# A change to a kernel

A Trainium2 kernel in Tile for eight cores. Each change is traced through the code before it is run; then its result is given, and at the end why.

## The inputs

From the reference program:

~~~python
kernel_name = 'mk_seq_postln_d1_jaxref_r4_9f0d09'
~~~

The reference program's inputs, by name, type and shape, before any split over the cores:

~~~text
L0_attn_query: bfloat16 [16, 512, 256]
L0_attn_wq: bfloat16 [256, 256]
L0_attn_wk: bfloat16 [256, 256]
L0_attn_wv: bfloat16 [256, 256]
L0_attn_wo: bfloat16 [256, 256]
L0_attn_Aq: bfloat16 [256, 8]
L0_attn_Bq: bfloat16 [8, 256]
L0_attn_Av: bfloat16 [256, 8]
L0_attn_Bv: bfloat16 [8, 256]
L0_ffn_W_exp: bfloat16 [256, 1024]
L0_ffn_b_exp: bfloat16 [1024]
L0_ffn_up_weights: bfloat16 [10, 512, 2, 2]
L0_ffn_up_bias: bfloat16 [1024]
L0_ffn_down_weights: bfloat16 [10, 512, 2, 2]
L0_ffn_W_con: bfloat16 [1024, 256]
L0_ffn_b_con: bfloat16 [256]
L0_ffn_down_bias: bfloat16 [256]
~~~

## The kernel

This version passes the check below.

~~~python
import math
import numpy as np
import ml_dtypes
from concourse import mybir
import concourse.bass as bass
from concourse import replica_groups as rg
from concourse.libnrt import PhysicalAddress
A = mybir.ActivationFunctionType
O = mybir.AluOpType
X = mybir.AxisListType.X
BF = mybir.dt.bfloat16
F32 = mybir.dt.float32
POOL = mybir.EngineType.Pool
SP = mybir.EngineType.SP
NB, T, D, H, DH, DHID = 2, 512, 256, 16, 16, 1024
EPS = 1e-5
bf16 = ml_dtypes.bfloat16
def input_shard_spec():
    return {"L0_attn_query": (("core_a", "core_b", "hbm"), None, None)}
def _target(arm, r):
    want = arm.logical - arm.logical % 8 + r
    return PhysicalAddress.from_phys(rg.logical_to_physical_core_id(want))
def _rope_tables():
    pos = np.arange(T, dtype=np.float32)
    i = np.arange(0, DH, 2, dtype=np.float32) / DH
    th = pos[:, None] / (np.float32(10000.0) ** i[None, :])
    sin, cos = np.sin(th).T, np.cos(th).T
    cos16 = np.repeat(cos, 2, axis=0)
    sin16 = np.repeat(sin, 2, axis=0)
    sin16[0::2] *= -1.0
    q = np.concatenate([cos16, sin16], 0)
    q = np.tile(q, (4, 1))
    return (
        q.astype(np.float32),
        np.tile(cos16, (8, 1)).astype(np.float32),
        np.tile(sin16, (8, 1)).astype(np.float32),
    )
def _sel_tables():
    fwd = np.zeros((16, 5, 2, 32), np.float32)
    bwd = np.zeros((16, 5, 2, 32), np.float32)
    for m in range(5):
        for x in range(32):
            fwd[x >> (m + 1), m, (x >> m) & 1, x] = 1.0
            bwd[x & ((1 << m) - 1), m, (x >> m) & 1, x] = 1.0
    return np.concatenate([fwd.reshape(16, -1), bwd.reshape(16, -1)], 1).astype(bf16)
def kernel(tc, ins, outs):
    nc = tc.nc
    import contextlib
    with contextlib.ExitStack() as st:
        _body(tc, nc, st, ins, outs[0])
def _body(tc, nc, st, ins, out):
    v, s, g, pe, sy = nc.vector, nc.scalar, nc.gpsimd, nc.tensor, nc.sync
    cst = st.enter_context(tc.sbuf_pool(name="cst", bufs=1))
    wk2 = st.enter_context(tc.sbuf_pool(name="wk2", bufs=2))
    wk4 = st.enter_context(tc.sbuf_pool(name="wk4", bufs=4))
    psc = st.enter_context(tc.psum_pool(name="psc", bufs=2))
    psg = st.enter_context(tc.psum_pool(name="psg", bufs=2))
    ppv = st.enter_context(tc.psum_pool(name="ppv", bufs=2))
    x = ins["L0_attn_query"]
    st.enter_context(nc.allow_non_contiguous_dma("small strided loads"))
    st.enter_context(nc.allow_low_precision("bf16 matmul operands"))
    xt = cst.tile([128, 8, D], BF, name="xt")
    xv = x.rearrange("b (j p) d -> p (b j) d", p=128)
    ident = cst.tile([128, 128], BF, name="ident")
    idd = nc.inline_tensor(np.eye(128).astype(bf16), name="c_ident")
    qtab, kcos, ksin = _rope_tables()
    d_qt = nc.inline_tensor(qtab, name="c_qtab")
    d_kc = nc.inline_tensor(kcos, name="c_kcos")
    d_ks = nc.inline_tensor(ksin, name="c_ksin")
    d_sel = nc.inline_tensor(_sel_tables(), name="c_sel")
    def wload(eng, key, name):
        t = cst.tile([128, 2, D], BF, name=name)
        eng.dma_start(out=t[:], in_=ins[key].rearrange("(k p) n -> p k n", p=128))
        return t
    sy.dma_start(out=ident[:], in_=idd[:, :])
    sy.dma_start(out=xt[:, 0:4, :], in_=xv[:, 0:4, :])
    wq = wload(s, "L0_attn_wq", "wq")
    aqv = cst.tile([128, 2, 2, 8], BF, name="aqv")
    bqv = cst.tile([8, 2, D], BF, name="bqv")
    for n, (a, b) in enumerate((("L0_attn_Aq", "L0_attn_Bq"), ("L0_attn_Av", "L0_attn_Bv"))):
        s.dma_start(out=aqv[:, n], in_=ins[a].rearrange("(k p) r -> p k r", p=128))
        s.dma_start(out=bqv[:, n], in_=ins[b][:, :])
    wkk = wload(s, "L0_attn_wk", "wkk")
    tq = cst.tile([128, T], F32, name="tq")
    sy.dma_start(out=tq[:], in_=d_qt[:, :])
    tkc = cst.tile([128, T], F32, name="tkc")
    tks = cst.tile([128, T], F32, name="tks")
    sy.dma_start(out=tkc[:], in_=d_kc[:, :])
    s.dma_start(out=tks[:], in_=d_ks[:, :])
    wv = wload(sy, "L0_attn_wv", "wv")
    wo = wload(sy, "L0_attn_wo", "wo")
    sy.dma_start(out=xt[:, 4:8, :], in_=xv[:, 4:8, :])
    wexp = cst.tile([128, 2, DHID], BF, name="wexp")
    sy.dma_start(out=wexp[:], in_=ins["L0_ffn_W_exp"].rearrange("(k p) n -> p k n", p=128))
    sel = cst.tile([16, 2, 5, 2, 32], BF, name="sel")
    sy.dma_start(out=sel[:].rearrange("p a b c d -> p (a b c d)"), in_=d_sel[:, :])
    wcon = cst.tile([128, 8, D], BF, name="wcon")
    wcv = ins["L0_ffn_W_con"].rearrange("(hi g l) d -> l hi g d", hi=32, g=8, l=4)
    for l in range(4):
        sy.dma_start(out=wcon[32 * l : 32 * l + 32], in_=wcv[l])
    bdat = [cst.tile([16, 31 * 128], BF, name=f"bdat{q}") for q in range(4)]
    def dslot(q, m):
        n = (1 << m) if q < 2 else (1 << (4 - m))
        order = range(5) if q < 2 else range(4, -1, -1)
        off = 0
        for mm in order:
            if mm == m:
                break
            off += (1 << mm) if q < 2 else (1 << (4 - mm))
        rows = (1 << (4 - m)) if q < 2 else (1 << m)
        return bdat[q][0:rows, off * 128 : (off + n) * 128].rearrange(
            "p (j b o i) -> p j b o i", j=n, b=32, o=2, i=2
        )
    uw, dw = ins["L0_ffn_up_weights"], ins["L0_ffn_down_weights"]
    for q in range(4):
        w = uw if q < 2 else dw
        for m in range(5):
            dst = dslot(q, m)
            if q % 2 == 1:
                src = w[5 + m].rearrange("(n j b) o i -> n j b o i", n=1 << (4 - m), j=1 << m, b=32)
            else:
                src = w[m].rearrange("(b n j) o i -> n j b o i", b=32, n=1 << (4 - m), j=1 << m)
            if q < 2:
                if q == 0:
                    for j in range(1 << m):
                        sy.dma_start(out=dst[:, j], in_=src[:, j])
                else:
                    sy.dma_start(out=dst.rearrange("p j b o i -> p (j b o i)"), in_=src.rearrange("n j b o i -> n (j b o i)"))
            else:
                srcp = src.rearrange("n j b o i -> j n b o i")
                if q == 2:
                    for j in range(1 << (4 - m)):
                        sy.dma_start(out=dst[:, j], in_=srcp[:, j])
                else:
                    sy.dma_start(
                        out=dst.rearrange("p j b o i -> p j (b o i)"), in_=srcp.rearrange("j n b o i -> j n (b o i)")
                    )
    bexp = cst.tile([128, 8], BF, name="bexp")
    sy.dma_start(out=bexp[:], in_=ins["L0_ffn_b_exp"].rearrange("(t p) -> p t", p=128))
    upb = cst.tile([1, DHID], BF, name="upb")
    sy.dma_start(out=upb[:], in_=ins["L0_ffn_up_bias"].rearrange("(a n) -> a n", a=1))
    obias = cst.tile([2, D], BF, name="obias")
    sy.dma_start(out=obias[0:1, :], in_=ins["L0_ffn_b_con"].rearrange("(a n) -> a n", a=1))
    sy.dma_start(out=obias[1:2, :], in_=ins["L0_ffn_down_bias"].rearrange("(a n) -> a n", a=1))
    ipad = cst.tile([128, 2, D], BF, name="ipad")
    g.memset(ipad[:], 0.0)
    onesr = cst.tile([2, 128], BF, name="onesr")
    g.memset(onesr[:], 1.0)
    neghalf = cst.tile([128, 1], F32, name="neghalf")
    g.memset(neghalf[:], -0.5)
    va = cst.tile([128, 8, H, DH + 1], BF, name="va")
    g.memset(va[:].rearrange("p a h e -> p (a h e)"), 1.0)
    for k in range(2):
        g.tensor_copy(ipad[:, k, 128 * k : 128 * k + 128], ident[:])
    bd = []
    for q in range(4):
        t = cst.tile([128, 8, 128], BF, name=f"bd{q}")
        g.memset(t[:].rearrange("p a b -> p (a b)"), 0.0)
        bd.append(t)
    pA = psg.tile([128, 1024], BF, name="pg")
    for n in range(2):
        for k in range(2):
            pe.transpose(pA[0:8, (2 * n + k) * 128 : (2 * n + k) * 128 + 128], aqv[:, n, k, :], ident[:])
    aT = cst.tile([8, 2, D], BF, name="aT")
    v.tensor_scalar(aT[:].rearrange("p a b -> p (a b)"), pA[0:8, 0:512], 4.0, None, O.mult)
    wqA = cst.tile([128, 2, H, 2, DH], BF, name="wqA")
    pW = psg.tile([128, 2, D], F32, name="pg")
    for k in range(2):
        pe.matmul(pW[:, k, :], aT[:, 0, 128 * k : 128 * k + 128], bqv[:, 0, :], start=True, stop=True)
    v.tensor_tensor(
        wqA[:, :, :, 0, :], pW[:].rearrange("p k (h d) -> p k h d", h=H), wq[:].rearrange("p k (h d) -> p k h d", h=H), O.add
    )
    def swap(eng, dst, src):
        for a in range(2):
            eng.tensor_copy(dst[a], src[1 - a])
    for k in range(2):
        sv = wqA[:, k, :, 0, :].rearrange("p h (i two) -> p h i two", two=2)
        dv = wqA[:, k, :, 1, :].rearrange("p h (i two) -> p h i two", two=2)
        swap(g, [dv[:, :, :, 0], dv[:, :, :, 1]], [sv[:, :, :, 0], sv[:, :, :, 1]])
    wkJ = cst.tile([128, 2, D], BF, name="wkJ")
    sv = wkk[:].rearrange("p k (n two) -> p (k n) two", two=2)
    dv = wkJ[:].rearrange("p k (n two) -> p (k n) two", two=2)
    swap(v, [dv[:, :, 0], dv[:, :, 1]], [sv[:, :, 0], sv[:, :, 1]])
    wve = cst.tile([128, 2, D], BF, name="wve")
    pW2 = psg.tile([128, 2, D], F32, name="pg")
    for k in range(2):
        pe.matmul(pW2[:, k, :], aT[:, 1, 128 * k : 128 * k + 128], bqv[:, 1, :], start=True, stop=True)
    v.tensor_tensor(wve[:], pW2[:], wv[:], O.add)
    xT = [cst.tile([128, 2, T], BF, name=f"xT{b}") for b in range(NB)]
    qT = [cst.tile([128, 4, T], BF, name=f"qT{b}") for b in range(NB)]
    kT = [cst.tile([128, 4, T], BF, name=f"kT{b}") for b in range(NB)]
    kd = [cst.tile([128, 2, T], BF, name=f"kd{b}") for b in range(NB)]
    def proj(b):
        px = psg.tile([128, 2, T], BF, name="pg")
        for i in range(4):
            for k in range(2):
                pe.transpose(px[:, k, 128 * i : 128 * i + 128], xt[:, 4 * b + i, 128 * k : 128 * k + 128], ident[:])
        v.tensor_copy(xT[b][:, 0], px[:, 0])
        s.copy(xT[b][:, 1], px[:, 1])
        for ht in range(2):
            pk = psg.tile([128, T], F32, name="pg")
            for k in range(2):
                pe.matmul(pk[:], wkk[:, k, 128 * ht : 128 * ht + 128], xT[b][:, k, :], start=k == 0, stop=k == 1)
            pj = psg.tile([128, T], F32, name="pg")
            for k in range(2):
                pe.matmul(pj[:], wkJ[:, k, 128 * ht : 128 * ht + 128], xT[b][:, k, :], start=k == 0, stop=k == 1)
            t1 = wk2.tile([128, T], BF, name="t1")
            t2 = wk2.tile([128, T], BF, name="t2")
            v.tensor_tensor(t1[:], pk[:], tkc[:], O.mult)
            v.tensor_tensor(t2[:], pj[:], tks[:], O.mult)
            v.tensor_tensor(kd[b][:, ht, :], t1[:], t2[:], O.add)
            for hh in range(8):
                h = 8 * ht + hh
                for c in range(2):
                    p0 = 32 * (h % 4) + 16 * c
                    sy.dma_start(out=kT[b][p0 : p0 + 16, h // 4, :], in_=kd[b][16 * hh : 16 * hh + 16, ht, :])
        for t4 in range(4):
            pq = psg.tile([128, T], F32, name="pg")
            for k in range(2):
                pe.matmul(
                    pq[:],
                    wqA[:, k, 4 * t4 : 4 * t4 + 4].rearrange("p h c d -> p (h c d)"),
                    xT[b][:, k, :],
                    start=k == 0,
                    stop=k == 1,
                )
            v.tensor_tensor(qT[b][:, t4, :], pq[:], tq[:], O.mult)
        for ip in range(2):
            pv_ = psg.tile([128, 2, D], F32, name="pg")
            for e in range(2):
                i = 2 * ip + e
                for k in range(2):
                    pe.matmul(pv_[:, e, :], xT[b][:, k, 128 * i : 128 * i + 128], wve[:, k, :], start=k == 0, stop=k == 1)
            v.tensor_copy(
                va[:, 4 * b + 2 * ip : 4 * b + 2 * ip + 2, :, 0:DH], pv_[:].rearrange("p e (h d) -> p e h d", h=H)
            )
    den = cst.tile([128, 8, H], F32, name="den")
    x1T = [cst.tile([128, 2, T], BF, name=f"x1T{b}") for b in range(NB)]
    def layernorm(ps, dst):
        stt = wk4.tile([128, 6], F32, name="stt")
        v.bn_stats(stt[:], ps)
        mv = wk4.tile([128, 2], F32, name="mv")
        v.bn_aggr(mv[:], stt[:])
        ve = wk4.tile([128, 1], F32, name="ve")
        g.tensor_scalar(ve[:], mv[:, 1:2], EPS, None, O.add)
        rs = wk4.tile([128, 1], F32, name="rs")
        g.tensor_tensor(rs[:], ve[:], neghalf[:], O.pow)
        v.tensor_scalar(dst, ps, mv[:, 0:1], rs[:], O.subtract, O.mult)
    def attn_tile(b, i):
        tt = 4 * b + i
        w = 128 * (i + 1)
        pvt = ppv.tile([128, H, DH + 1], F32, name="pv")
        nt4 = {0: 4, 1: 2, 2: 1, 3: 1}[i]
        for u in range(2 * 4 // nt4):
            rg0, t0 = 2 * (u % 2), nt4 * (u // 2)
            sc = psc.tile([128, 2, 512], F32, name="sc")
            for n in range(nt4):
                for j in range(i + 1):
                    for e in range(2):
                        r = 32 * (rg0 + e)
                        pe.matmul(
                            sc[:, e, n * w + 128 * j : n * w + 128 * j + 128],
                            kT[b][r : r + 32, t0 + n, 128 * j : 128 * j + 128],
                            qT[b][r : r + 32, t0 + n, 128 * i : 128 * i + 128],
                            start=True,
                            stop=True,
                            tile_position=(r, 0),
                        )
            pt = wk4.tile([128, 2, nt4, i + 1, 128], BF, name=f"pt{i}", tag="pt")
            s.activation(
                pt[:].rearrange("p e n j q -> p e (n j q)"), sc[:, :, 0 : nt4 * w], A.Exp, scale=0.25
            )
            dg = pt[:, :, :, i, :]
            g.affine_select(dg, dg, [[0, 2], [0, nt4], [1, 128]], O.is_ge, 0.0, base=0, channel_multiplier=-1)
            for n in range(nt4):
                for e in range(2):
                    h = 4 * (t0 + n) + rg0 + e
                    for j in range(i + 1):
                        pe.matmul(pvt[:, h, :], pt[:, e, n, j, :], va[:, 4 * b + j, h, :], start=j == 0, stop=j == i)
        v.tensor_copy(den[:, tt, :], pvt[:, :, DH])
        rec = wk2.tile([128, H], F32, name="rec")
        v.reciprocal(rec[:], den[:, tt, :])
        at = wk2.tile([128, H, DH], BF, name="at")
        v.tensor_tensor(at[:], pvt[:, :, 0:DH], rec[:].unsqueeze(2).to_broadcast([128, H, DH]), O.mult)
        pT = psg.tile([128, 2, 128], BF, name="pg")
        for k in range(2):
            pe.transpose(pT[:, k, :], at[:].rearrange("p h d -> p (h d)")[:, 128 * k : 128 * k + 128], ident[:])
        aTt = wk2.tile([128, 2, 128], BF, name="aTt")
        v.tensor_copy(aTt[:], pT[:])
        po = psg.tile([128, D], F32, name="pg")
        for k in range(2):
            pe.matmul(po[:], aTt[:, k, :], wo[:, k, :], start=k == 0, stop=False)
        for k in range(2):
            pe.matmul(po[:], xT[b][:, k, 128 * i : 128 * i + 128], ipad[:, k, :], start=False, stop=k == 1)
        x1 = wk2.tile([128, D], BF, name="x1")
        layernorm(po[:], x1[:])
        pT2 = psg.tile([128, 2, 128], BF, name="pg")
        for k in range(2):
            pe.transpose(pT2[:, k, :], x1[:, 128 * k : 128 * k + 128], ident[:])
        v.tensor_copy(x1T[b][:, :, 128 * i : 128 * i + 128], pT2[:])
    W1 = cst.tile([128, 2, DHID], BF, name="W1")
    W2 = cst.tile([128, 8, D], BF, name="W2")
    b1 = cst.tile([128, 8], F32, name="b1")
    def fold():
        pb = cst.tile([128, 32, 32], BF, name="pb")
        prev = {}
        for step in range(5):
            n = 1 << step
            pf = psc.tile([128, 2, 512], F32, name="sc")
            for q in range(4):
                m = step if q < 2 else 4 - step
                rows = 16 >> step
                rows = (1 << (4 - m)) if q < 2 else (1 << m)
                dat = dslot(q, m)
                for half in range((n + 7) // 8):
                    j0, j1 = 8 * half, min(8 * half + 8, n)
                    for z in range(2):
                        src = dat[:, j0:j1, :, :, z] if q < 2 else dat[:, j0:j1, :, z, :]
                        pe.matmul(
                            pf[32 * q : 32 * q + 32, half, 0 : (j1 - j0) * 64].rearrange(
                                "p (j b z) -> p j b z", j=j1 - j0, b=32
                            ),
                            sel[0:rows, q // 2, m, z, :],
                            src,
                            start=z == 0,
                            stop=z == 1,
                            tile_position=(0, 32 * q),
                        )
            pfv = pf[:].rearrange("p e n -> p (e n)")[:, 0 : n * 64].rearrange("p (j b z) -> p j b z", j=n, b=32)
            cur = cst.tile([128, 32, 2 * n], F32, name=f"prod{step}") if step < 4 else pb
            for d in range(2):
                ps_ = slice(64 * d, 64 * d + 64)
                if step == 0:
                    v.tensor_copy(cur[ps_], pfv[ps_, 0])
                    continue
                for z in range(2):
                    if d == 0:
                        o = cur[ps_, :, z * n : z * n + n]
                    else:
                        o = cur[ps_].rearrange("p b (j z) -> p b j z", z=2)[:, :, :, z]
                    v.tensor_tensor(o, prev[0][ps_], pfv[ps_, :, :, z].rearrange("p j b -> p b j"), O.mult)
            prev[0] = cur
        for q in range(4):
            for l in range(4):
                sy.dma_start(
                    out=bd[q][32 * l : 32 * l + 32, :, 32 * l : 32 * l + 32],
                    in_=pb[32 * q : 32 * q + 32].rearrange("p (t l) c -> p l t c", l=4)[:, l],
                )
        weT = cst.tile([128, 8, D + 1], BF, name="weT", tag="f0")
        v.tensor_copy(weT[:, :, D], bexp[:])
        for t2 in range(2):
            pt_ = psg.tile([128, 4, D], BF, name="pg")
            for t in range(4):
                for k in range(2):
                    pe.transpose(
                        pt_[:, t, 128 * k : 128 * k + 128], wexp[:, k, 128 * (4 * t2 + t) : 128 * (4 * t2 + t) + 128], ident[:]
                    )
            v.tensor_copy(weT[:, 4 * t2 : 4 * t2 + 4, 0:D], pt_[:])
        yT = cst.tile([128, 8, D + 1], BF, name="yT", tag="f1")
        for t in range(8):
            py = psg.tile([128, D + 1], F32, name="pg")
            pe.matmul(py[:], bd[0][:, t, :], weT[:, t, :], start=True, stop=True)
            v.tensor_copy(yT[:, t, :], py[:])
        yP = cst.tile([128, 8, D + 1], BF, name="yP", tag="f2")
        for a in range(4):
            for l in range(4):
                for g8 in range(8):
                    sy.dma_start(
                        out=yP[32 * l + a : 32 * l + 32 : 4, g8, :] if False else yP[bass.ds(32 * l + a, 8, 4), g8, :],
                        in_=yT[32 * a + 4 * g8 + l : 32 * a + 4 * g8 + l + 1, :, :],
                    )
        for dh in range(2):
            W1v = W1[:, dh, :].rearrange("p (hi g l) -> p g l hi", hi=32, g=8)
            for g2 in range(2):
                pw = psg.tile([128, 4, 128], F32, name="pg")
                for gg in range(4):
                    pe.matmul(
                        pw[:, gg, :], yP[:, 4 * g2 + gg, 128 * dh : 128 * dh + 128], bd[1][:, 4 * g2 + gg, :], start=True, stop=True
                    )
                v.tensor_copy(W1v[:, 4 * g2 : 4 * g2 + 4], pw[:].rearrange("p g (l hi) -> p g l hi", l=4))
        b1r = cst.tile([1, DHID], BF, name="b1r")
        b1v = b1r[:].rearrange("p (hi g l) -> p g l hi", hi=32, g=8)
        for g2 in range(2):
            pw = psg.tile([128, 4, 128], F32, name="pg")
            for gg in range(4):
                pe.matmul(pw[0:1, gg, :], yP[:, 4 * g2 + gg, D : D + 1], bd[1][:, 4 * g2 + gg, :], start=True, stop=True)
            v.tensor_copy(b1v[:, 4 * g2 : 4 * g2 + 4], pw[0:1].rearrange("p g (l hi) -> p g l hi", l=4))
        pb1 = psg.tile([128, 8], F32, name="pg")
        for t in range(8):
            pe.matmul(pb1[:, t : t + 1], b1r[:, 128 * t : 128 * t + 128], onesr[0:1, 0:1], start=True, stop=False)
            pe.matmul(pb1[:, t : t + 1], upb[:, 128 * t : 128 * t + 128], onesr[0:1, 0:1], start=False, stop=True)
        v.tensor_copy(b1[:], pb1[:])
        z_ = cst.tile([128, 8, D], BF, name="z_", tag="f0")
        for g8 in range(8):
            pz = psg.tile([128, D], F32, name="pg")
            pe.matmul(pz[:], bd[3][:, g8, :], wcon[:, g8, :], start=True, stop=True)
            v.tensor_copy(z_[:, g8, :], pz[:])
        zP = cst.tile([128, 8, D], BF, name="zP", tag="f1")
        for a in range(4):
            for l in range(4):
                for g8 in range(8):
                    sy.dma_start(
                        out=zP[32 * a + 4 * g8 + l : 32 * a + 4 * g8 + l + 1, :, :],
                        in_=z_[bass.ds(32 * l + a, 8, 4), g8, :],
                    )
        for t in range(8):
            pw = psg.tile([128, D], F32, name="pg")
            pe.matmul(pw[:], bd[2][:, t, :], zP[:, t, :], start=True, stop=True)
            v.tensor_copy(W2[:, t, :], pw[:])
    oall = cst.tile([128, 8, D], BF, name="oall")
    recv = cst.tile([128, 8, 8, D], BF, name="recv")
    def ffn(b, i0, i1):
        n = 128 * (i1 - i0)
        gT = wk2.tile([128, 8, T], BF, name="gT")
        for ht in range(8):
            ph = psg.tile([128, T], F32, name="pg")
            for k in range(2):
                pe.matmul(
                    ph[:, 0:n], W1[:, k, 128 * ht : 128 * ht + 128], x1T[b][:, k, 128 * i0 : 128 * i1], start=k == 0, stop=k == 1
                )
            s.activation(gT[:, ht, 0:n], ph[:, 0:n], A.Gelu, bias=b1[:, ht : ht + 1])
        for i in range(i0, i1):
            py = psg.tile([128, D], F32, name="pg")
            q = 128 * (i - i0)
            for ht in range(8):
                pe.matmul(py[:], gT[:, ht, q : q + 128], W2[:, ht, :], start=ht == 0, stop=False)
            for k in range(2):
                pe.matmul(py[:], x1T[b][:, k, 128 * i : 128 * i + 128], ipad[:, k, :], start=False, stop=False)
            pe.matmul(py[:], onesr[:], obias[:], start=False, stop=True)
            layernorm(py[:], oall[:, 4 * b + i, :])
    pid = sy.partition_id()
    def send(cc, h, t0, t1):
        for arm in tc.SwitchCoreId([POOL], n=128):
            me = arm.logical % 8
            pa = _target(arm, 0)
            if me != 0:
                mask = rg.get_dma_mask_from_physical(arm.pa.phys, pa.phys)
                cc.remote_dma(
                    recv[:, me, t0:t1, :],
                    oall[:, t0:t1, :],
                    remote_sem=cc.sems[h],
                    pid=pa.pnc,
                    routing_id=pa.rid,
                    dma_engine_mask=mask,
                )
            else:
                if h == 0:
                    cc.wait_entry_barrier(synchronizes=[recv[:]])
                cc.wait_inc(cc.sems[h], 3 * 16 + 4 * 8, acquire=[recv[:, :, t0:t1, :]])
        ov = out.rearrange("(r b) (j p) d -> r p (b j) d", r=8, p=128)
        with tc.If(pid == 0):
            for r in range(8):
                src = oall[:, t0:t1, :] if r == 0 else recv[:, r, t0:t1, :]
                sy.dma_start(out=ov[r][:, t0:t1, :], in_=src)
    g.memset(recv[:, :, 0, 0:1], 0.0)
    proj(0)
    for i in range(4):
        attn_tile(0, i)
    proj(1)
    fold()
    for i in range(4):
        attn_tile(1, i)
    with tc.collective(replica_groups=[list(range(8))], shared_outs=[recv[:]], sems=2) as cc:
        ffn(0, 0, 4)
        send(cc, 0, 0, 4)
        ffn(1, 0, 4)
        send(cc, 1, 4, 8)
~~~

## The check

Each version is built for the chip and then run in the instruction-level simulator with its race detector on. The run must end, and the outputs must be finite and agree with the reference within bounds. A version can fail by a data race, a semaphore race, a deadlock, NaN or inf, wrong values, a read of memory that it has not written, or a refusal by the build. The simulator fills memory that was never written with NaN and refuses most reads of bytes that still belong to an earlier tile. Tile gives a tile its slot at its first write; tiles of one tag take their slots in the order in which the code first writes them, while other ready work may be reordered; a deadlock over slots is found when the kernel is built.

## Change 1, to the kernel above

~~~diff
--- before.py
+++ after.py
@@ -28,21 +28,16 @@
     cos16 = np.repeat(cos, 2, axis=0)
     sin16 = np.repeat(sin, 2, axis=0)
     sin16[0::2] *= -1.0
-    q = np.concatenate([cos16, sin16], 0)
-    q = np.tile(q, (4, 1))
-    return (
-        q.astype(np.float32),
-        np.tile(cos16, (8, 1)).astype(np.float32),
-        np.tile(sin16, (8, 1)).astype(np.float32),
-    )
-def _sel_tables():
-    fwd = np.zeros((16, 5, 2, 32), np.float32)
-    bwd = np.zeros((16, 5, 2, 32), np.float32)
-    for m in range(5):
-        for x in range(32):
-            fwd[x >> (m + 1), m, (x >> m) & 1, x] = 1.0
-            bwd[x & ((1 << m) - 1), m, (x >> m) & 1, x] = 1.0
-    return np.concatenate([fwd.reshape(16, -1), bwd.reshape(16, -1)], 1).astype(bf16)
+    q = np.stack([cos16, sin16], 1).reshape(32, T)
+    return np.stack([np.tile(q, (4, 1)), np.tile(cos16, (8, 1)), np.tile(sin16, (8, 1))], 1).astype(bf16)
+def _ipad():
+    e = np.zeros((128, 2, D), np.float32)
+    for k in range(2):
+        e[:, k, 128 * k : 128 * k + 128] = np.eye(128)
+    return e.astype(bf16)
+def _diag(t, rows, l):
+    v = t[rows].rearrange("p (t x) -> p t x", x=132)[:, :, l : l + 128]
+    return v.rearrange("p t (j h) -> p j t h", h=32)[:, :, :, 0]
 def kernel(tc, ins, outs):
     nc = tc.nc
     import contextlib
@@ -59,123 +54,92 @@
     x = ins["L0_attn_query"]
     st.enter_context(nc.allow_non_contiguous_dma("small strided loads"))
     st.enter_context(nc.allow_low_precision("bf16 matmul operands"))
+    drm = st.enter_context(tc.tile_pool(name="drm", bufs=1, space=bass.MemoryType.DRAM))
+    w2d = drm.tile([8, 4, 32, D], BF, name="w2d")
     xt = cst.tile([128, 8, D], BF, name="xt")
     xv = x.rearrange("b (j p) d -> p (b j) d", p=128)
-    ident = cst.tile([128, 128], BF, name="ident")
-    idd = nc.inline_tensor(np.eye(128).astype(bf16), name="c_ident")
-    qtab, kcos, ksin = _rope_tables()
-    d_qt = nc.inline_tensor(qtab, name="c_qtab")
-    d_kc = nc.inline_tensor(kcos, name="c_kcos")
-    d_ks = nc.inline_tensor(ksin, name="c_ksin")
-    d_sel = nc.inline_tensor(_sel_tables(), name="c_sel")
+    ipad = cst.tile([128, 2, D], BF, name="ipad")
+    ident = ipad[:, 0, 0:128]
+    d_ip = nc.inline_tensor(_ipad(), name="c_ipad")
+    d_tab = nc.inline_tensor(_rope_tables(), name="c_rope")
     def wload(eng, key, name):
         t = cst.tile([128, 2, D], BF, name=name)
         eng.dma_start(out=t[:], in_=ins[key].rearrange("(k p) n -> p k n", p=128))
         return t
-    sy.dma_start(out=ident[:], in_=idd[:, :])
-    sy.dma_start(out=xt[:, 0:4, :], in_=xv[:, 0:4, :])
-    wq = wload(s, "L0_attn_wq", "wq")
+    sy.dma_start(out=ipad[:], in_=d_ip[:, :, :])
+    s.dma_start(out=xt[:, 0:4, :], in_=xv[:, 0:4, :])
+    wkk = wload(sy, "L0_attn_wk", "wkk")
     aqv = cst.tile([128, 2, 2, 8], BF, name="aqv")
     bqv = cst.tile([8, 2, D], BF, name="bqv")
     for n, (a, b) in enumerate((("L0_attn_Aq", "L0_attn_Bq"), ("L0_attn_Av", "L0_attn_Bv"))):
         s.dma_start(out=aqv[:, n], in_=ins[a].rearrange("(k p) r -> p k r", p=128))
         s.dma_start(out=bqv[:, n], in_=ins[b][:, :])
-    wkk = wload(s, "L0_attn_wk", "wkk")
-    tq = cst.tile([128, T], F32, name="tq")
-    sy.dma_start(out=tq[:], in_=d_qt[:, :])
-    tkc = cst.tile([128, T], F32, name="tkc")
-    tks = cst.tile([128, T], F32, name="tks")
-    sy.dma_start(out=tkc[:], in_=d_kc[:, :])
-    s.dma_start(out=tks[:], in_=d_ks[:, :])
-    wv = wload(sy, "L0_attn_wv", "wv")
+    tab = cst.tile([128, 3, T], BF, name="tab")
+    sy.dma_start(out=tab[:], in_=d_tab[:, :, :])
+    tq, tkc, tks = tab[:, 0], tab[:, 1], tab[:, 2]
+    wq = wload(sy, "L0_attn_wq", "wq")
+    wv = wload(s, "L0_attn_wv", "wv")
     wo = wload(sy, "L0_attn_wo", "wo")
     sy.dma_start(out=xt[:, 4:8, :], in_=xv[:, 4:8, :])
+    W4 = cst.tile([128, 80, 4], BF, name="W4")
+    uw, dw = ins["L0_ffn_up_weights"], ins["L0_ffn_down_weights"]
+    for q, w in ((0, uw), (2, dw)):
+        g.dma_start(
+            out=W4[32 * q : 32 * q + 32].rearrange("b (m e) o -> b m (e o)", m=5),
+            in_=w[0:5].rearrange("m (b e) o i -> b m (e o i)", e=16),
+        )
+        sy.dma_start(out=W4[32 * q + 32 : 32 * q + 64], in_=w[5:10].rearrange("m (e b) o i -> b (m e) (o i)", e=16))
     wexp = cst.tile([128, 2, DHID], BF, name="wexp")
     sy.dma_start(out=wexp[:], in_=ins["L0_ffn_W_exp"].rearrange("(k p) n -> p k n", p=128))
-    sel = cst.tile([16, 2, 5, 2, 32], BF, name="sel")
-    sy.dma_start(out=sel[:].rearrange("p a b c d -> p (a b c d)"), in_=d_sel[:, :])
+    weT = cst.tile([128, 8, D + 1], BF, name="weT")
+    sy.dma_start(out=weT[:, :, D], in_=ins["L0_ffn_b_exp"].rearrange("(t p) -> p t", p=128))
     wcon = cst.tile([128, 8, D], BF, name="wcon")
     wcv = ins["L0_ffn_W_con"].rearrange("(hi g l) d -> l hi g d", hi=32, g=8, l=4)
     for l in range(4):
         sy.dma_start(out=wcon[32 * l : 32 * l + 32], in_=wcv[l])
-    bdat = [cst.tile([16, 31 * 128], BF, name=f"bdat{q}") for q in range(4)]
-    def dslot(q, m):
-        n = (1 << m) if q < 2 else (1 << (4 - m))
-        order = range(5) if q < 2 else range(4, -1, -1)
-        off = 0
-        for mm in order:
-            if mm == m:
-                break
-            off += (1 << mm) if q < 2 else (1 << (4 - mm))
-        rows = (1 << (4 - m)) if q < 2 else (1 << m)
-        return bdat[q][0:rows, off * 128 : (off + n) * 128].rearrange(
-            "p (j b o i) -> p j b o i", j=n, b=32, o=2, i=2
-        )
-    uw, dw = ins["L0_ffn_up_weights"], ins["L0_ffn_down_weights"]
-    for q in range(4):
-        w = uw if q < 2 else dw
-        for m in range(5):
-            dst = dslot(q, m)
-            if q % 2 == 1:
-                src = w[5 + m].rearrange("(n j b) o i -> n j b o i", n=1 << (4 - m), j=1 << m, b=32)
-            else:
-                src = w[m].rearrange("(b n j) o i -> n j b o i", b=32, n=1 << (4 - m), j=1 << m)
-            if q < 2:
-                if q == 0:
-                    for j in range(1 << m):
-                        sy.dma_start(out=dst[:, j], in_=src[:, j])
-                else:
-                    sy.dma_start(out=dst.rearrange("p j b o i -> p (j b o i)"), in_=src.rearrange("n j b o i -> n (j b o i)"))
-            else:
-                srcp = src.rearrange("n j b o i -> j n b o i")
-                if q == 2:
-                    for j in range(1 << (4 - m)):
-                        sy.dma_start(out=dst[:, j], in_=srcp[:, j])
-                else:
-                    sy.dma_start(
-                        out=dst.rearrange("p j b o i -> p j (b o i)"), in_=srcp.rearrange("j n b o i -> j n (b o i)")
-                    )
-    bexp = cst.tile([128, 8], BF, name="bexp")
-    sy.dma_start(out=bexp[:], in_=ins["L0_ffn_b_exp"].rearrange("(t p) -> p t", p=128))
-    upb = cst.tile([1, DHID], BF, name="upb")
-    sy.dma_start(out=upb[:], in_=ins["L0_ffn_up_bias"].rearrange("(a n) -> a n", a=1))
+    upb = cst.tile([128, 8], BF, name="upb")
+    ubv = ins["L0_ffn_up_bias"].rearrange("(hi g j) -> j hi g", hi=32, g=8, j=4)
+    for j in range(4):
+        sy.dma_start(out=upb[32 * j : 32 * j + 32, :], in_=ubv[j])
     obias = cst.tile([2, D], BF, name="obias")
     sy.dma_start(out=obias[0:1, :], in_=ins["L0_ffn_b_con"].rearrange("(a n) -> a n", a=1))
     sy.dma_start(out=obias[1:2, :], in_=ins["L0_ffn_down_bias"].rearrange("(a n) -> a n", a=1))
-    ipad = cst.tile([128, 2, D], BF, name="ipad")
-    g.memset(ipad[:], 0.0)
+    pidg = g.partition_id()
     onesr = cst.tile([2, 128], BF, name="onesr")
     g.memset(onesr[:], 1.0)
     neghalf = cst.tile([128, 1], F32, name="neghalf")
     g.memset(neghalf[:], -0.5)
     va = cst.tile([128, 8, H, DH + 1], BF, name="va")
-    g.memset(va[:].rearrange("p a h e -> p (a h e)"), 1.0)
-    for k in range(2):
-        g.tensor_copy(ipad[:, k, 128 * k : 128 * k + 128], ident[:])
-    bd = []
-    for q in range(4):
-        t = cst.tile([128, 8, 128], BF, name=f"bd{q}")
-        g.memset(t[:].rearrange("p a b -> p (a b)"), 0.0)
-        bd.append(t)
+    g.memset(va[:, :, :, DH], 1.0)
+    L0 = cst.tile([128, 1056], BF, name="L0")
+    L3 = cst.tile([128, 1056], BF, name="L3")
+    BD1 = cst.tile([128, 4, 32], BF, name="BD1")
+    BD2 = cst.tile([128, 4, 32], BF, name="BD2")
+    snd = cst.tile([128, D + 2], BF, name="snd")
+    snd2 = cst.tile([128, D], BF, name="snd2")
+    for t in (L0, L3):
+        g.memset(t[:], 0.0)
+    for t in (BD1, BD2):
+        g.memset(t[:].rearrange("p b c -> p (b c)"), 0.0)
     pA = psg.tile([128, 1024], BF, name="pg")
     for n in range(2):
         for k in range(2):
-            pe.transpose(pA[0:8, (2 * n + k) * 128 : (2 * n + k) * 128 + 128], aqv[:, n, k, :], ident[:])
+            pe.transpose(pA[0:8, (2 * n + k) * 128 : (2 * n + k) * 128 + 128], aqv[:, n, k, :], ident)
     aT = cst.tile([8, 2, D], BF, name="aT")
     v.tensor_scalar(aT[:].rearrange("p a b -> p (a b)"), pA[0:8, 0:512], 4.0, None, O.mult)
-    wqA = cst.tile([128, 2, H, 2, DH], BF, name="wqA")
+    wqA = cst.tile([128, 2, H, DH, 2], BF, name="wqA")
     pW = psg.tile([128, 2, D], F32, name="pg")
     for k in range(2):
         pe.matmul(pW[:, k, :], aT[:, 0, 128 * k : 128 * k + 128], bqv[:, 0, :], start=True, stop=True)
     v.tensor_tensor(
-        wqA[:, :, :, 0, :], pW[:].rearrange("p k (h d) -> p k h d", h=H), wq[:].rearrange("p k (h d) -> p k h d", h=H), O.add
+        wqA[:, :, :, :, 0], pW[:].rearrange("p k (h d) -> p k h d", h=H), wq[:].rearrange("p k (h d) -> p k h d", h=H), O.add
     )
     def swap(eng, dst, src):
         for a in range(2):
             eng.tensor_copy(dst[a], src[1 - a])
     for k in range(2):
-        sv = wqA[:, k, :, 0, :].rearrange("p h (i two) -> p h i two", two=2)
-        dv = wqA[:, k, :, 1, :].rearrange("p h (i two) -> p h i two", two=2)
+        sv = wqA[:, k, :, :, 0].rearrange("p h (i two) -> p h i two", two=2)
+        dv = wqA[:, k, :, :, 1].rearrange("p h (i two) -> p h i two", two=2)
         swap(g, [dv[:, :, :, 0], dv[:, :, :, 1]], [sv[:, :, :, 0], sv[:, :, :, 1]])
     wkJ = cst.tile([128, 2, D], BF, name="wkJ")
     sv = wkk[:].rearrange("p k (n two) -> p (k n) two", two=2)
@@ -194,7 +158,7 @@
         px = psg.tile([128, 2, T], BF, name="pg")
         for i in range(4):
             for k in range(2):
-                pe.transpose(px[:, k, 128 * i : 128 * i + 128], xt[:, 4 * b + i, 128 * k : 128 * k + 128], ident[:])
+                pe.transpose(px[:, k, 128 * i : 128 * i + 128], xt[:, 4 * b + i, 128 * k : 128 * k + 128], ident)
         v.tensor_copy(xT[b][:, 0], px[:, 0])
         s.copy(xT[b][:, 1], px[:, 1])
         for ht in range(2):
@@ -206,25 +170,23 @@
                 pe.matmul(pj[:], wkJ[:, k, 128 * ht : 128 * ht + 128], xT[b][:, k, :], start=k == 0, stop=k == 1)
             t1 = wk2.tile([128, T], BF, name="t1")
             t2 = wk2.tile([128, T], BF, name="t2")
-            v.tensor_tensor(t1[:], pk[:], tkc[:], O.mult)
-            v.tensor_tensor(t2[:], pj[:], tks[:], O.mult)
+            v.tensor_tensor(t1[:], pk[:], tkc, O.mult)
+            v.tensor_tensor(t2[:], pj[:], tks, O.mult)
             v.tensor_tensor(kd[b][:, ht, :], t1[:], t2[:], O.add)
-            for hh in range(8):
-                h = 8 * ht + hh
-                for c in range(2):
-                    p0 = 32 * (h % 4) + 16 * c
-                    sy.dma_start(out=kT[b][p0 : p0 + 16, h // 4, :], in_=kd[b][16 * hh : 16 * hh + 16, ht, :])
+        for c in range(2):
+            for a in range(2):
+                sy.dma_start(out=kT[b][bass.ds(c, 64, 2), a::2, :], in_=kd[b][64 * a : 64 * a + 64, :, :])
         for t4 in range(4):
             pq = psg.tile([128, T], F32, name="pg")
             for k in range(2):
                 pe.matmul(
                     pq[:],
-                    wqA[:, k, 4 * t4 : 4 * t4 + 4].rearrange("p h c d -> p (h c d)"),
+                    wqA[:, k, 4 * t4 : 4 * t4 + 4].rearrange("p h d c -> p (h d c)"),
                     xT[b][:, k, :],
                     start=k == 0,
                     stop=k == 1,
                 )
-            v.tensor_tensor(qT[b][:, t4, :], pq[:], tq[:], O.mult)
+            v.tensor_tensor(qT[b][:, t4, :], pq[:], tq, O.mult)
         for ip in range(2):
             pv_ = psg.tile([128, 2, D], F32, name="pg")
             for e in range(2):
@@ -284,7 +246,7 @@
         v.tensor_tensor(at[:], pvt[:, :, 0:DH], rec[:].unsqueeze(2).to_broadcast([128, H, DH]), O.mult)
         pT = psg.tile([128, 2, 128], BF, name="pg")
         for k in range(2):
-            pe.transpose(pT[:, k, :], at[:].rearrange("p h d -> p (h d)")[:, 128 * k : 128 * k + 128], ident[:])
+            pe.transpose(pT[:, k, :], at[:].rearrange("p h d -> p (h d)")[:, 128 * k : 128 * k + 128], ident)
         aTt = wk2.tile([128, 2, 128], BF, name="aTt")
         v.tensor_copy(aTt[:], pT[:])
         po = psg.tile([128, D], F32, name="pg")
@@ -296,117 +258,79 @@
         layernorm(po[:], x1[:])
         pT2 = psg.tile([128, 2, 128], BF, name="pg")
         for k in range(2):
-            pe.transpose(pT2[:, k, :], x1[:, 128 * k : 128 * k + 128], ident[:])
+            pe.transpose(pT2[:, k, :], x1[:, 128 * k : 128 * k + 128], ident)
         v.tensor_copy(x1T[b][:, :, 128 * i : 128 * i + 128], pT2[:])
-    W1 = cst.tile([128, 2, DHID], BF, name="W1")
+    recvW = cst.tile([128, 8, 258], BF, name="recvW")
     W2 = cst.tile([128, 8, D], BF, name="W2")
     b1 = cst.tile([128, 8], F32, name="b1")
     def fold():
-        pb = cst.tile([128, 32, 32], BF, name="pb")
-        prev = {}
-        for step in range(5):
-            n = 1 << step
-            pf = psc.tile([128, 2, 512], F32, name="sc")
-            for q in range(4):
-                m = step if q < 2 else 4 - step
-                rows = 16 >> step
-                rows = (1 << (4 - m)) if q < 2 else (1 << m)
-                dat = dslot(q, m)
-                for half in range((n + 7) // 8):
-                    j0, j1 = 8 * half, min(8 * half + 8, n)
-                    for z in range(2):
-                        src = dat[:, j0:j1, :, :, z] if q < 2 else dat[:, j0:j1, :, z, :]
-                        pe.matmul(
-                            pf[32 * q : 32 * q + 32, half, 0 : (j1 - j0) * 64].rearrange(
-                                "p (j b z) -> p j b z", j=j1 - j0, b=32
-                            ),
-                            sel[0:rows, q // 2, m, z, :],
-                            src,
-                            start=z == 0,
-                            stop=z == 1,
-                            tile_position=(0, 32 * q),
+        W4v = W4[:].rearrange("p (m e) (o i) -> p m e o i", m=5, o=2)
+        prev = None
+        for m in range(5):
+            nb, r = 1 << (4 - m), 1 << m
+            cur = cst.tile([128, 32, 2 << m], F32 if m < 4 else BF, name=f"prod{m}")
+            if m == 0:
+                g.tensor_copy(cur[:].rearrange("p (n i) o -> p n i o", i=2), W4v[:, 0].rearrange("p n o i -> p n i o"))
+            else:
+                cv = cur[:].rearrange("p (n i r) (o f) -> p n i r o f", i=2, r=r, o=2)
+                pv_ = prev[:].rearrange("p (n i r) f -> p n i r f", i=2, r=r)
+                wv_ = W4v[:, m].rearrange("p (n f) o i -> p n f o i", n=nb)
+                for i in range(2):
+                    for o in range(2):
+                        g.tensor_tensor(
+                            cv[:, :, i, :, o, :],
+                            pv_[:, :, i],
+                            wv_[:, :, :, o, i].unsqueeze(2).to_broadcast([128, nb, r, r]),
+                            O.mult,
                         )
-            pfv = pf[:].rearrange("p e n -> p (e n)")[:, 0 : n * 64].rearrange("p (j b z) -> p j b z", j=n, b=32)
-            cur = cst.tile([128, 32, 2 * n], F32, name=f"prod{step}") if step < 4 else pb
-            for d in range(2):
-                ps_ = slice(64 * d, 64 * d + 64)
-                if step == 0:
-                    v.tensor_copy(cur[ps_], pfv[ps_, 0])
-                    continue
-                for z in range(2):
-                    if d == 0:
-                        o = cur[ps_, :, z * n : z * n + n]
-                    else:
-                        o = cur[ps_].rearrange("p b (j z) -> p b j z", z=2)[:, :, :, z]
-                    v.tensor_tensor(o, prev[0][ps_], pfv[ps_, :, :, z].rearrange("p j b -> p b j"), O.mult)
-            prev[0] = cur
-        for q in range(4):
-            for l in range(4):
-                sy.dma_start(
-                    out=bd[q][32 * l : 32 * l + 32, :, 32 * l : 32 * l + 32],
-                    in_=pb[32 * q : 32 * q + 32].rearrange("p (t l) c -> p l t c", l=4)[:, l],
-                )
-        weT = cst.tile([128, 8, D + 1], BF, name="weT", tag="f0")
-        v.tensor_copy(weT[:, :, D], bexp[:])
+            prev = cur
+        PT = cst.tile([128, 32, 32], BF, name="PT")
+        v.transpose(PT[0:64], prev[0:64].rearrange("p a b -> p b a"))
+        v.transpose(PT[64:128], prev[64:128])
+        for l in range(4):
+            ql = slice(32 * l, 32 * l + 32)
+            g.tensor_copy(
+                _diag(L0, ql, l),
+                PT[0:32, bass.ds(pidg * 4, 4), l::4],
+            )
+            g.tensor_copy(BD1[ql, l, :], PT[32:64, :, bass.ds(pidg * 4 + l, 1)].rearrange("p a b -> p (a b)"))
+            g.tensor_copy(BD2[ql, l, :], PT[64:96, :, bass.ds(pidg * 4 + l, 1)].rearrange("p a b -> p (a b)"))
+            g.tensor_copy(_diag(L3, ql, l), PT[96:128, bass.ds(pidg * 4, 4), l::4])
         for t2 in range(2):
             pt_ = psg.tile([128, 4, D], BF, name="pg")
             for t in range(4):
                 for k in range(2):
                     pe.transpose(
-                        pt_[:, t, 128 * k : 128 * k + 128], wexp[:, k, 128 * (4 * t2 + t) : 128 * (4 * t2 + t) + 128], ident[:]
+                        pt_[:, t, 128 * k : 128 * k + 128], wexp[:, k, 128 * (4 * t2 + t) : 128 * (4 * t2 + t) + 128], ident
                     )
-            v.tensor_copy(weT[:, 4 * t2 : 4 * t2 + 4, 0:D], pt_[:])
-        yT = cst.tile([128, 8, D + 1], BF, name="yT", tag="f1")
+            (v.tensor_copy, s.copy)[t2](weT[:, 4 * t2 : 4 * t2 + 4, 0:D], pt_[:])
+        py = psg.tile([128, D + 1], F32, name="pg")
         for t in range(8):
-            py = psg.tile([128, D + 1], F32, name="pg")
-            pe.matmul(py[:], bd[0][:, t, :], weT[:, t, :], start=True, stop=True)
-            v.tensor_copy(yT[:, t, :], py[:])
-        yP = cst.tile([128, 8, D + 1], BF, name="yP", tag="f2")
-        for a in range(4):
-            for l in range(4):
-                for g8 in range(8):
-                    sy.dma_start(
-                        out=yP[32 * l + a : 32 * l + 32 : 4, g8, :] if False else yP[bass.ds(32 * l + a, 8, 4), g8, :],
-                        in_=yT[32 * a + 4 * g8 + l : 32 * a + 4 * g8 + l + 1, :, :],
-                    )
-        for dh in range(2):
-            W1v = W1[:, dh, :].rearrange("p (hi g l) -> p g l hi", hi=32, g=8)
-            for g2 in range(2):
-                pw = psg.tile([128, 4, 128], F32, name="pg")
-                for gg in range(4):
-                    pe.matmul(
-                        pw[:, gg, :], yP[:, 4 * g2 + gg, 128 * dh : 128 * dh + 128], bd[1][:, 4 * g2 + gg, :], start=True, stop=True
-                    )
-                v.tensor_copy(W1v[:, 4 * g2 : 4 * g2 + 4], pw[:].rearrange("p g (l hi) -> p g l hi", l=4))
-        b1r = cst.tile([1, DHID], BF, name="b1r")
-        b1v = b1r[:].rearrange("p (hi g l) -> p g l hi", hi=32, g=8)
-        for g2 in range(2):
-            pw = psg.tile([128, 4, 128], F32, name="pg")
-            for gg in range(4):
-                pe.matmul(pw[0:1, gg, :], yP[:, 4 * g2 + gg, D : D + 1], bd[1][:, 4 * g2 + gg, :], start=True, stop=True)
-            v.tensor_copy(b1v[:, 4 * g2 : 4 * g2 + 4], pw[0:1].rearrange("p g (l hi) -> p g l hi", l=4))
-        pb1 = psg.tile([128, 8], F32, name="pg")
+            pe.matmul(py[:], L0[:, 128 * t : 128 * t + 128], weT[:, t, :], start=t == 0, stop=t == 7)
+        yP = cst.tile([128, D + 1], BF, name="yP")
+        v.tensor_copy(yP[:], py[:])
+        pw = psg.tile([128, D + 1], F32, name="pg")
+        b1m = BD1[:].rearrange("p j h -> p (j h)")
+        for k in range(2):
+            pe.matmul(pw[:, 128 * k : 128 * k + 128], yP[:, 128 * k : 128 * k + 128], b1m, start=True, stop=True)
+        pe.matmul(pw[:, D : D + 1], b1m, yP[:, D : D + 1], start=True, stop=True)
+        v.tensor_copy(snd[:, 0:D], pw[:, 0:D])
+        v.tensor_copy(snd[:, D : D + 1], pw[:, D : D + 1])
+        v.tensor_tensor(snd[:, D + 1 : D + 2], pw[:, D : D + 1], snd[:, D : D + 1], O.subtract)
+        pz = psg.tile([128, D], F32, name="pg")
         for t in range(8):
-            pe.matmul(pb1[:, t : t + 1], b1r[:, 128 * t : 128 * t + 128], onesr[0:1, 0:1], start=True, stop=False)
-            pe.matmul(pb1[:, t : t + 1], upb[:, 128 * t : 128 * t + 128], onesr[0:1, 0:1], start=False, stop=True)
-        v.tensor_copy(b1[:], pb1[:])
-        z_ = cst.tile([128, 8, D], BF, name="z_", tag="f0")
-        for g8 in range(8):
-            pz = psg.tile([128, D], F32, name="pg")
-            pe.matmul(pz[:], bd[3][:, g8, :], wcon[:, g8, :], start=True, stop=True)
-            v.tensor_copy(z_[:, g8, :], pz[:])
-        zP = cst.tile([128, 8, D], BF, name="zP", tag="f1")
-        for a in range(4):
-            for l in range(4):
-                for g8 in range(8):
-                    sy.dma_start(
-                        out=zP[32 * a + 4 * g8 + l : 32 * a + 4 * g8 + l + 1, :, :],
-                        in_=z_[bass.ds(32 * l + a, 8, 4), g8, :],
-                    )
-        for t in range(8):
-            pw = psg.tile([128, D], F32, name="pg")
-            pe.matmul(pw[:], bd[2][:, t, :], zP[:, t, :], start=True, stop=True)
-            v.tensor_copy(W2[:, t, :], pw[:])
+            pe.matmul(pz[:], L3[:, 128 * t : 128 * t + 128], wcon[:, t, :], start=t == 0, stop=t == 7)
+        zP = cst.tile([128, D], BF, name="zP")
+        v.tensor_copy(zP[:], pz[:])
+        pw2 = psg.tile([128, D], F32, name="pg")
+        pe.matmul(pw2[:], BD2[:].rearrange("p j h -> p (j h)"), zP[:], start=True, stop=True)
+        v.tensor_copy(snd2[:], pw2[:])
+    def gathered():
+        wd = w2d[:].rearrange("r a l d -> (r a) (l d)").rearrange("h (g j d) -> j h g d", g=8, j=4)
+        for j in range(4):
+            (sy if j % 2 else s).dma_start(out=W2[32 * j : 32 * j + 32], in_=wd[j])
+        v.tensor_tensor(b1[:], recvW[:, :, D], recvW[:, :, D + 1], O.add)
+        v.tensor_tensor(b1[:], b1[:], upb[:], O.add)
     oall = cst.tile([128, 8, D], BF, name="oall")
     recv = cst.tile([128, 8, 8, D], BF, name="recv")
     def ffn(b, i0, i1):
@@ -416,7 +340,7 @@
             ph = psg.tile([128, T], F32, name="pg")
             for k in range(2):
                 pe.matmul(
-                    ph[:, 0:n], W1[:, k, 128 * ht : 128 * ht + 128], x1T[b][:, k, 128 * i0 : 128 * i1], start=k == 0, stop=k == 1
+                    ph[:, 0:n], recvW[:, ht, 128 * k : 128 * k + 128], x1T[b][:, k, 128 * i0 : 128 * i1], start=k == 0, stop=k == 1
                 )
             s.activation(gT[:, ht, 0:n], ph[:, 0:n], A.Gelu, bias=b1[:, ht : ht + 1])
         for i in range(i0, i1):
@@ -454,12 +378,24 @@
                 sy.dma_start(out=ov[r][:, t0:t1, :], in_=src)
     g.memset(recv[:, :, 0, 0:1], 0.0)
     proj(0)
-    for i in range(4):
-        attn_tile(0, i)
-    proj(1)
+    attn_tile(0, 0)
+    attn_tile(0, 1)
     fold()
-    for i in range(4):
-        attn_tile(1, i)
+    with tc.collective(replica_groups=[list(range(8))], shared_outs=[recvW[:], w2d[:]], sems=2) as cc:
+        n1 = cc.remote_dma_broadcast_einops(recvW[:], snd[:], remote_sem=cc.sems[0], repeat="R p f -> S p R f")
+        n2 = cc.remote_dma_broadcast_einops(
+            w2d[:].rearrange("r a l d -> r (a l) d"), snd2[:], remote_sem=cc.sems[1], repeat="R p f -> S R p f"
+        )
+        attn_tile(0, 2)
+        attn_tile(0, 3)
+        proj(1)
+        attn_tile(1, 0)
+        attn_tile(1, 1)
+        cc.wait_inc(cc.sems[0], n1, acquire=[recvW[:]])
+        cc.wait_inc(cc.sems[1], n2, acquire=[w2d[:]])
+        gathered()
+        attn_tile(1, 2)
+        attn_tile(1, 3)
     with tc.collective(replica_groups=[list(range(8))], shared_outs=[recv[:]], sems=2) as cc:
         ffn(0, 0, 4)
         send(cc, 0, 0, 4)
~~~

### Trace

1. Hunks in order.
 - Tables: `_rope_tables` returns one bf16 `[128,3,T]` array with q rows interleaved; `_ipad` and `_diag` are new; `_sel_tables` is gone.
 - Loads: `ident` is a view of `ipad`. New are `tab`, `W4`, `weT` (bias column by DMA), `upb` as `[128,8]`, DRAM tile `w2d`, and zeroed `L0`, `L3`, `BD1`, `BD2`. `sel`, `bdat` and `bd` are gone.
 - `wqA` becomes `[.., H, DH, 2]`; the `kT` DMAs become four per batch.
 - `fold` becomes Pool products, a VectorE transpose, per-core slices by `pidg`, and `snd`/`snd2`.
 - `gathered` fills `W2` and `b1`; `ffn` reads `recvW` instead of `W1`.
 - Main: a first collective of two broadcasts and two waits.

2. Do q and k rows still agree? `np.stack([cos16, sin16], 1).reshape(32, T)` puts row 2d+c on (d,c). The stationary view `p h d c -> p (h d c)` gives the same 2d+c inside each 32-row head. For k, `kT[b][bass.ds(c, 64, 2), a::2, :]` takes `kd` partition 64a+x to partition c+2x. With x=16h'+d that is 32h'+2d+c. The column block is 2ht+a, and the head in `kd` is 8ht+4a+h', so h//4=2ht+a and h%4=h'. First case (c=0,a=0,x=0) is partition 0; last (c=1,a=1,x=63) is partition 127. The four DMAs cover all of `kT`, and they follow both `ht` writes of `kd`. The slice's nominal end is 129 at c=1. The passing `bass.ds(32 * l + a, 8, 4)` reaches 131 for l=a=3, so the constructor does not reject that.

3. Does `ident = ipad[:, 0, 0:128]` hold an identity? `_ipad` writes `np.eye(128)` at k=0, columns 0:128, and the DMA into `ipad` precedes every transpose. `va` column DH comes from `g.memset(va[:, :, :, DH], 1.0)`, and columns 0:DH from `proj`. Nothing there stays unwritten.

4. `W4` indexing. Levels 0 to 4 use block (b e), e of 16, on partitions 32q; levels 5 to 9 use (e b). In the source, `(m e)` merges: e steps 32·4=128 elements, 16 of them make 2048, which is m's step. Each side's slowest dim is 32, and the short-run DMA has 2560 runs over 16 engines, far below 65,535.

5. Products by hand.
 - m=0: `cur` is `[128,32,2]`, n=16, with `W4v[:, 0]` reordered to n,i,o: x=(n,i), feature o.
 - m=2: nb=4, r=4, prev has 4 features; the operands are each `[128,4,4,4]`. `cur[(n,i,r),(o,f)] = prev[(n,i,r),f]·W[n,f,o,i]`, which applies level 2 after levels 0 and 1.
 - m=4: nb=1, r=16, output bf16 `[128,32,32]`. Three free dims per operand, SBUF only, so Pool may run them.
 For down, the old code built the same product from the output side; the matrix is the same up to fp32 order.

6. Transposes. The Trainium skill's VectorE page says 32×32 blocks transpose independently. For q=0,1 the `p b a` view gives PT[in, out, b]; for q=2,3 it gives PT[out, in, b]. These are the partition roles the old `bd` had: input for up, output for down. Both operands are bf16 and 64 partitions is two whole bands. Every byte of `PT` is written before Pool reads it.

7. `_diag`: does each tile slice catch only its own entries? An entry lands at 132t+l+32j = 128t+(4t+l+32j). For t=0,l=0,j=0 that is 0; for t=3,l=2,j=1 it is 384+46; for t=7,l=3,j=3 it is 896+127=1023. The local column is 32j+b, always under 128, so slices do not leak. The remaining columns hold the memset's zeros. `py[32j+b]` is then intermediate index 4r+j of block b, summed over t with start at t=0 and stop at t=7.

8. Second up stage. `BD1[ql, l, :]` is PT[32:64, :, 4r+l], so rows 32l+b map to column 32l+h. `pw[d, 128k+32j+h]` is W1 for feature 32h+4r+j, and column D holds the bias on partition 32j+h. The 257 fp32 columns take 1028 bytes of one bank; each matmul is its own group on disjoint columns, and the skill's PSUM page says a start clears bits, not data. The bias is sent as a high and a residual bf16 part, added in `gathered`. `upb` on (j hi) and g is feature 32hi+4g+j, the same order.

9. Down. `wcon[32l+hi, g]` is feature 32hi+4g+l, matching L3's b=4t+l. `pw2[32j+low]` is feature 128r+32j+low, natural order in `w2d`. `gathered` reads `h (g j d) -> j h g d`, giving W2[32j+h, g], feature 32h+4g+j, equal to the `gT` order.

10. New operands. Pool copies shift partitions to 32l; all start on multiples of 32. The `(a b)` merge after `bass.ds(...,1)` has a size-1 inner dim. `pidg` comes from Pool itself and every use is on Pool; for eight cores 4r+3 ends at 31. Could a Pool copy read `PT` stale? VectorE writes it, so Tile puts a semaphore between them.

11. Slots. `psg` stays two banks, `psc` four, `ppv` two. In `fold` the order is two `pt_`, `py`, `pw`, `pz`, `pw2`; each is evacuated by VectorE or ScalarE without needing a later `pg` tile. Pool's products wait only for `W4`. No cycle appears. SBUF shrinks, since `bdat` alone was about 31 KiB.

12. Collective. `n1` and `n2` are returned by the broadcasts and each waits on its own semaphore, so one stream cannot satisfy the other's wait. Every core issues both sends before its two `wait_inc` calls, and the data sent, `snd` and `snd2`, depends on local work only. `recvW` and `w2d` have no memset, unlike `recv`; is their first write covered? The broadcast takes them as destination, and `acquire=[recvW[:]]` precedes every read. The bodies of the broadcast call and its entry barrier are not printed, so this stays open but shows no fault. `snd` and `snd2` are never rewritten.

13. Precision: bf16 rope tables add about 2^-9 relative error to q and k, which were rounded to bf16 already; W1 and W2 keep the old rounding points.

14. Forecast: no fault follows from the printed lines. The riskiest new access is the remote-written `recvW`/`w2d`, closed by `cc.wait_inc(cc.sems[0], n1, acquire=[recvW[:]])` and its twin. The remaining doubt is a builder refusal over the transpose view or the dynamic slices. A pass is expected.

Verdict before the run: it passes the check (chance of passing: 75 in 100).

### Result

The version passed the check.

## Why change 1 passed

A near version produced NaN or inf:

~~~text
concourse.bass_interp.WorkerFailure: Worker process crashed during simulation: 1 (exit code 1), 2 (exit code 1)
Worker 1 raised bass_rust.NonfiniteError: snd_170 has 1 nan elements, 0.0030281007751937986%
(The other workers' errors are in this exception's `raised`, and on stderr.)
~~~

From that version to this one:

~~~diff
--- before.py
+++ after.py
@@ -316,5 +316,6 @@
         pe.matmul(pw[:, D : D + 1], b1m, yP[:, D : D + 1], start=True, stop=True)
         v.tensor_copy(snd[:, 0:D], pw[:, 0:D])
-        v.tensor_copy(snd[:, D : D + 2].bitcast(F32), pw[:, D : D + 1])
+        v.tensor_copy(snd[:, D : D + 1], pw[:, D : D + 1])
+        v.tensor_tensor(snd[:, D + 1 : D + 2], pw[:, D : D + 1], snd[:, D : D + 1], O.subtract)
         pz = psg.tile([128, D], F32, name="pg")
         for t in range(8):
@@ -329,5 +330,6 @@
         for j in range(4):
             (sy if j % 2 else s).dma_start(out=W2[32 * j : 32 * j + 32], in_=wd[j])
-        v.tensor_tensor(b1[:], recvW[:, :, 256:258].bitcast(F32).rearrange("p r o -> p (r o)"), upb[:], O.add)
+        v.tensor_tensor(b1[:], recvW[:, :, D], recvW[:, :, D + 1], O.add)
+        v.tensor_tensor(b1[:], b1[:], upb[:], O.add)
     oall = cst.tile([128, 8, D], BF, name="oall")
     recv = cst.tile([128, 8, 8, D], BF, name="recv")
~~~

The near version breaks in the two bias columns of `snd`, a bf16 tile that the first broadcast sends.

In the near version, `v.tensor_copy(snd[:, D : D + 2].bitcast(F32), pw[:, D : D + 1])` lays one fp32 value over two bf16 elements. The low half is then arbitrary mantissa bits. Where its eight exponent bits are all ones and the rest is nonzero, it is a bf16 NaN, although the fp32 is finite.

The message gives 1 NaN element in `snd_170`, 0.0030281%. That is 1 of 128 × 258 = 33024, so a single element. It names no instruction; likely it was the broadcast reading `snd` as bf16. Bitcasting back inside `gathered` does not help, since the error concerns `snd` on the sender.

The message shows the check that decides: the simulator raised an error because `snd`, counted in its own bf16 elements, held a NaN, whatever the fp32 value laid over them.

The passing version writes the rounded value to column D and `pw[:, D : D + 1]` minus that value to column D + 1. Both are real bf16 numbers, and `gathered` adds them into the fp32 `b1`. The subtract has one PSUM and one SBUF input, within the PSUM page's limit of one.

The near version's run covers only this; whether a chip's plain byte copy would care about a NaN pattern was not run.

The trace in hindsight. The forecast was right. Step 8 comes nearest: "The bias is sent as a high and a residual bf16 part" describes the protecting lines. It never asks what fp32 bits in a bf16 tile would do. Step 14 ranks the acquire of `recvW`/`w2d` highest instead.

Recounted: 1023 in step 7, 1028 bytes in step 8, 2560 runs in step 4, ends 129 and 131 in step 2.

Step 12 rested on an unprinted broadcast body. As called here, `cc.wait_inc` itself holds no engine; the reads of the acquired buffers wait. The pass settles, for the simulator, that doubt and step 14's about the transpose view and dynamic slices.

To carry over. When a change packs fp32 bits into a bf16 tile to carry them through a send, check that each half, read as bf16, is always finite; a high part plus a bf16 residual is.
